# A change to a kernel

A Trainium2 kernel in raw Bass. Each change is traced through the code before it is run; then its result is given, and at the end why.

## The inputs

From the reference program:

~~~python
kernel_name = 'mk_gnn_resnorm_d1_gnn_r8_119b18'
_drawn_inputs = setup_inputs
def setup_inputs(seed: int=0):
    np.random.seed(seed)
    _w = jnp.asarray
    def _rec_inputs():
        import jax
        import jax.numpy as jnp
        _gk = jax.random.key(seed)
        x = -0.0003713 + 1 * jax.random.normal(jax.random.fold_in(_gk, 1), (12500, 128), jnp.float32)
        _s = jax.random.randint(jax.random.fold_in(_gk, 2), (100000,), 0, 12500, jnp.int32)
        _d = jax.random.randint(jax.random.fold_in(_gk, 3), (100000,), 0, 12500, jnp.int32)
        _loop = jnp.arange(12500, dtype=jnp.int32)
        src = jnp.concatenate([_s, _d, _loop])
        dst = jnp.concatenate([_d, _s, _loop])
        _o = jnp.argsort(dst, stable=True)
        src = src[_o]
        dst = dst[_o]
        edge_type_8 = jax.random.randint(jax.random.fold_in(_gk, 12), (212500,), 0, 8, jnp.int32)
        return (x, src, dst, edge_type_8)
    x, src, dst, edge_type_8 = _rec_inputs()
    def _L0_gnn_setup():
        import jax, jax.numpy as jnp
        import numpy as np
        N_NODES = 12500
        N_EDGES = 75000
        HID = 128
        N_ETYPES = 8
        key = jax.random.key(seed)
        ks = jax.random.split(key, 10)
        s = 1.0 / np.sqrt(HID)
        return {'h': jax.random.normal(ks[0], (N_NODES, HID), dtype=jnp.float32), 'edge_index': jax.random.randint(ks[1], (2, N_EDGES), 0, N_NODES, dtype=jnp.int64), 'edge_type': jax.random.randint(ks[2], (N_EDGES,), 0, N_ETYPES, dtype=jnp.int64), 'message_W': jax.random.uniform(ks[3], (N_ETYPES, HID, HID), jnp.float32, -s, s), 'message_b': jax.random.uniform(ks[4], (N_ETYPES, HID), jnp.float32, -s, s), 'gru_w_ih': jax.random.uniform(ks[5], (3 * HID, HID), jnp.float32, -s, s), 'gru_w_hh': jax.random.uniform(ks[6], (3 * HID, HID), jnp.float32, -s, s), 'gru_b_ih': jax.random.uniform(ks[7], (3 * HID,), jnp.float32, -s, s), 'gru_b_hh': jax.random.uniform(ks[8], (3 * HID,), jnp.float32, -s, s)}
    _L0_gnn_all = _L0_gnn_setup()
    _L0_gnn_in = {k: v for k, v in _L0_gnn_all.items() if k in ('message_W', 'message_b', 'gru_w_ih', 'gru_w_hh', 'gru_b_ih', 'gru_b_hh')}
    del _L0_gnn_all
    return {'x': x, 'src': src, 'dst': dst, 'edge_type_8': edge_type_8, 'L0_gnn_message_W': _L0_gnn_in['message_W'], 'L0_gnn_message_b': _L0_gnn_in['message_b'], 'L0_gnn_gru_w_ih': _L0_gnn_in['gru_w_ih'], 'L0_gnn_gru_w_hh': _L0_gnn_in['gru_w_hh'], 'L0_gnn_gru_b_ih': _L0_gnn_in['gru_b_ih'], 'L0_gnn_gru_b_hh': _L0_gnn_in['gru_b_hh']}
def setup_inputs(seed=0):
    import zlib
    import numpy as np
    out = dict(_drawn_inputs(seed))
    spreads = {}
    factors = {'L0_gnn_gru_b_ih': 4.308, 'L0_gnn_gru_b_hh': 5.666}
    for name, (base, spread) in spreads.items():
        noise = np.random.default_rng([zlib.crc32(name.encode()), seed]).standard_normal(out[name].shape)
        drawn = base * np.exp(spread * noise) if base else spread * noise
        out[name] = jnp.asarray(drawn.astype(out[name].dtype))
    for name, factor in factors.items():
        out[name] = (out[name] * factor).astype(out[name].dtype)
    return out
~~~

## The kernel

This version passes the check below. Parts that the changes do not touch are left out, as marked.

~~~python
from contextlib import ExitStack
import concourse.bass as bass
from concourse import mybir
P = 128
F32 = mybir.dt.float32
BF16 = mybir.dt.bfloat16
I32 = mybir.dt.int32
ALU = mybir.AluOpType
ACT = mybir.ActivationFunctionType
AX = mybir.AxisListType.X
EPS = 1e-5
NEWTON = 3
def gnn_kernel(nc, x, src, dst, etype, w_msg, b_msg, w_ih, w_hh, b_ih, b_hh, out):
    ds = bass.ds
    NODES, HID = x.shape
# ... lines 16 to 18 left out
    NODE_TILES = -(-NODES // P)
    ROUND = -(-TILES // NODE_TILES)
    GROUPS = (6, 6, 5)
    START = (0, 6, 12)
    SPAN = 16
    WINDOW = 64
    LAG = 2
    LAST = TILES - (NODE_TILES - 1) * ROUND
    LAST_GROUPS = 2
    assert sum(GROUPS) == ROUND and LAST == GROUPS[0] + GROUPS[1] and HID == P
    BLOCKS = -(-TILES // P)
# ... lines 30 to 34 left out
    NODE_LAST = NODES - (NODE_TILES - 1) * P
    GATE = 3 * HID
# ... lines 37 to 39 left out
    PARTS = 3
    acc = nc.dram_tensor("message_rows", (ACC_ROWS, HID), F32, kind="Internal").ap()
    ctx = ExitStack()
    with ctx:
        def sb(name, shape, dt=F32):
            return ctx.enter_context(nc.sbuf_tensor(name, shape, dt))
        def pb(name):
            return ctx.enter_context(nc.psum_tensor(name, [P, 512], F32))
        def sem(name):
            return ctx.enter_context(nc.semaphore(name))
        dst_rows = sb("dst_rows", [P, BLOCKS, P], I32)
        src_rows = sb("src_rows", [P, BLOCKS, P], I32)
        type_rows = sb("type_rows", [P, BLOCKS, P], I32)
        src_f = sb("src_f", [P, BLOCKS, P])
# ... lines 54 to 59 left out
        first_dst = sb("first_dst", [1, ROW], I32)
        offset = sb("offset", [1, ROW], I32)
        round_dst = sb("round_dst", [NODE_TILES, ROUND], I32)
        round_off = sb("round_off", [NODE_TILES, ROUND])
        round_rise = sb("round_rise", [NODE_TILES, ROUND])
        bound = sb("bound", [1, NODE_TILES], I32)
# ... lines 66 to 70 left out
        fits = sb("fits", [1, 1], I32)
        ident = sb("ident", [P, P])
# ... lines 73 to 75 left out
        iota_i = sb("iota_i", [P, SPAN], I32)
        iota_f = sb("iota_f", [P, SPAN])
        spare_i = sb("spare_i", [P, 1], I32)
        spare_f = sb("spare_f", [P, 1])
        w_type = sb("w_type", [P, TYPES, HID])
        b_type = sb("b_type", [P, HID])
        b_wide = sb("b_wide", [P, TYPES * HID])
        w_ih_rows = sb("w_ih_rows", [P, 3, HID])
        w_hh_rows = sb("w_hh_rows", [P, 3, HID])
        w_ih_T = sb("w_ih_T", [P, GATE])
        w_hh_T = sb("w_hh_T", [P, GATE])
        bi_row = sb("bi_row", [1, GATE])
        bh_row = sb("bh_row", [1, GATE])
# ... lines 89 to 91 left out
        bias_parts = sb("bias_parts", [P, 512], BF16)
        rows012 = sb("rows012", [P, P], BF16)
        zeros_f = sb("zeros_f", [P, 512])
        idx = sb("idx", [P, ROUND], I32)
        rows = sb("rows", [P, ROUND, HID])
        rest = [sb(f"rest{c}", [P, n, HID]) for c, n in enumerate(GROUPS)]
        parts = [sb(f"parts{c}", [P, n, PARTS, HID], BF16) for c, n in enumerate(GROUPS)]
        node_mask = [sb(f"node_mask{c}", [P, n, SPAN], BF16) for c, n in enumerate(GROUPS)]
        type_mask = [sb(f"type_mask{c}", [P, n, P], BF16) for c, n in enumerate(GROUPS)]
        onehot = [sb(f"onehot{c}", [P, n, SPAN, TYPES], BF16) for c, n in enumerate(GROUPS)]
# ... lines 102 to 127 stand in the diff
        g_idx = sb("g_idx", [P, 1], I32)
        g_col = sb("g_col", [P, 1])
        g_wide = g_square[0]
        g_types = sb("g_types", [P, TYPES])
        g_rows = sb("g_rows", [P, HID])
# ... lines 133 to 138 left out
        g_row = sb("g_row", [P, 1], I32)
        g_msg = g_square[4]
        g_sum = g_square[5]
        g_acc = sb("g_acc", [P, HID])
# ... lines 143 to 150 stand in the diff
        src_in = sem("src_in")
        type_in = sem("type_in")
        weights_in = sem("weights_in")
        consts = sem("consts")
# ... lines 155 to 158 left out
        src0_turned = sem("src0_turned")
# ... lines 160 to 169 left out
        turned_copied = sem("turned_copied")
        bad_ready = sem("bad_ready")
        bad_summed = sem("bad_summed")
        fits_ready = sem("fits_ready")
        gathered = [sem(f"gathered{k}") for k in range(ROUND)]
        hi_ready = [sem(f"hi_ready{c}") for c in range(3)]
        rest_ready = [sem(f"rest_ready{c}") for c in range(3)]
# ... lines 177 to 182 left out
        tiles_done = [sem(f"tiles_done{c}") for c in range(3)]
        sums_read = [sem(f"sums_read{c}") for c in range(3)]
        sums_copied = [sem(f"sums_copied{c}") for c in range(3)]
        applied = sem("applied")
        window_added = [sem(f"window_added{c}") for c in range(2)]
        added = sem("added")
        x_in = sem("x_in")
        x_kept = sem("x_kept")
        xt_ready = sem("xt_ready")
        xt_copied = sem("xt_copied")
        messages_copied = sem("messages_copied")
        gates_ready = sem("gates_ready")
        rz_ready = sem("rz_ready")
        rh_ready = sem("rh_ready")
        pre_ready = sem("pre_ready")
        n_ready = sem("n_ready")
        d_ready = sem("d_ready")
        zd_ready = sem("zd_ready")
        h_ready = sem("h_ready")
        y_ready = sem("y_ready")
        stats_ready = sem("stats_ready")
        mv_ready = sem("mv_ready")
        root_step = [sem(f"root_step{n}") for n in range(3 + 3 * NEWTON)]
        out_ready = sem("out_ready")
        out_stored = sem("out_stored")
# ... lines 208 to 220 left out
        g_sum_copied = sem("g_sum_copied")
        g_added = sem("g_added")
        g_acc_in = sem("g_acc_in")
        g_acc_turned = sem("g_acc_turned")
# ... lines 225 to 230 stand in the diff
        def load_flag(engine):
            engine.wait_ge(fits_ready, 1)
            return nc.values_load(fits[0:1, 0:1], engines=[engine.engine], min_val=0, max_val=1,
# ... lines 234 to 239 stand in the diff
            for r in range(LAG + 2):
                body(r, False)
            with engine.Fori(LAG + 2, NODE_TILES - 2) as r:
# ... lines 243 to 249 left out
        def wait_used(engine, semaphore, count):
            if not (isinstance(count, int) and count == 0):
                engine.wait_ge(semaphore, count)
        @block.sync
        def _(sp):
            def load_rows(tile, values, done):
                whole = (BLOCKS - 1) * P * P
                sp.dma_start(tile[:, 1:BLOCKS - 1, :],
                             values[P * P:whole].rearrange("(b p e) -> p b e", p=P, e=P)).then_inc(done, 16)
                sp.dma_start(tile[0:FULL, BLOCKS - 1, :],
                             values[whole:whole + FULL * P].rearrange("(p e) -> p e", e=P)).then_inc(done, 16)
                sp.dma_start(tile[FULL:FULL + 1, BLOCKS - 1, 0:REST],
                             values[EDGES - REST:EDGES].rearrange("(p e) -> p e", p=1)).then_inc(done, 16)
            sp.dma_start(src_rows[:, 0, :], src[0:P * P].rearrange("(p e) -> p e", e=P)).then_inc(src0_in, 16)
            sp.dma_start(dst_rows[:, 0, :], dst[0:P * P].rearrange("(p e) -> p e", e=P)).then_inc(dst_in, 16)
            sp.wait_ge(filled, N_FILLED)
            load_rows(dst_rows, dst, dst_in)
            load_rows(src_rows, src, src_in)
            sp.dma_start(type_rows[:, 0, :], etype[0:P * P].rearrange("(p e) -> p e", e=P)).then_inc(type_in, 16)
            load_rows(type_rows, etype, type_in)
            sp.wait_ge(zeroed, N_ZEROED)
            sp.dma_start(w_ih_rows[:, :, :], w_ih.rearrange("(a p) h -> p a h", p=P)).then_inc(weights_in, 16)
            sp.dma_start(w_hh_rows[:, :, :], w_hh.rearrange("(a p) h -> p a h", p=P)).then_inc(weights_in, 16)
            sp.dma_start(w_type[:, :, :], w_msg.rearrange("t h d -> h t d")).then_inc(weights_in, 16)
            sp.dma_start(b_type[0:TYPES, :], b_msg).then_inc(weights_in, 16)
# ... lines 275 to 287 stand in the diff
                    sp.dma_start(bias_parts[n:n + 1, :], bias_part[n][0:1, :]).then_inc(bias_in, 16)
# ... lines 289 to 308 stand in the diff
            nc.gpsimd.memset(ones[:], 1.0).then_inc(consts, 1)
            nc.gpsimd.iota(iota_i[:], pattern=[[1, SPAN]], base=0, channel_multiplier=0).then_inc(consts, 1)
            nc.gpsimd.iota(bound[:], pattern=[[P, NODE_TILES]], base=-P * (LAG - 1),
# ... lines 312 to 314 left out
            nc.gpsimd.affine_select(out=ident[:], in_=ident[:], compare_op=ALU.not_equal, fill=1.0, base=0,
# ... lines 316 to 318 left out
            def gather_group(due, c):
                pool.wait_ge(idx_ready[c], due)
                for k in range(START[c], START[c] + GROUPS[c]):
                    nc.gpsimd.indirect_dma_start(
                        out=rows[:, k, :], out_offset=None, in_=x[:, :],
                        in_offset=bass.IndirectOffsetOnAxis(ap=idx[:, k:k + 1], axis=0),
                    ).then_inc(gathered[k], 16)
            nc.gpsimd.memset(messages_T[:, 0:ZERO_A], 0.0).then_inc(messages_zero, 1)
# ... lines 327 to 329 left out
            with pool.If(flag):
                with pool.Fori(2, NODE_TILES) as due:
                    for c in range(3):
                        pool.wait_ge(fits_ready, 1)
# ... lines 334 to 336 left out
            with pool.Else():
                pool.wait_ge(messages_zero, N_MESSAGES_ZERO)
                nc.gpsimd.dma_start(acc.rearrange("(p r) d -> p (r d)", p=P), messages_T[:, :]).then_inc(g_added, 16)
                pool.wait_ge(g_added, 16)
                with pool.Fori(1, TILES + 1) as due:
                    pool.wait_ge(fits_ready, 1)
# ... lines 343 to 347 left out
                    pool.wait_ge(fits_ready, 1)
                    pool.wait_ge(g_sum_copied, due)
                    nc.gpsimd.indirect_dma_start(
                        out=acc[:, :], out_offset=bass.IndirectOffsetOnAxis(ap=g_row[:, 0:1], axis=0),
                        in_=g_sum[:, :], in_offset=None, compute_op=ALU.add,
                    ).then_inc(g_added, 16)
                    pool.wait_ge(g_added, (due + 1) * 16)
        @block.scalar
        def _(act):
            act.wait_ge(src0_in, 16)
# ... lines 358 to 364 stand in the diff
                act.dma_start(first_dst[0:1, 0:TILES],
                              dst[0:EDGES:P].rearrange("(p e) -> p e", p=1)).then_inc(first_in, 16)
                lot = (NODE_TILES - 2) * ROUND * P
# ... lines 368 to 374 left out
            nc.scalar.activation(src_f[:, 1:BLOCKS, :], src_rows[:, 1:BLOCKS, :], ACT.Copy).then_inc(src_f_ready, 1)
            def next_indices(r, c):
                a = r * ROUND + START[c]
                nc.scalar.activation(idx[:, START[c]:START[c] + GROUPS[c]], src_T[:, ds(a, GROUPS[c])],
                                     ACT.Copy).then_inc(idx_ready[c], 1)
            def hi_part(r, c):
                for k in range(START[c], START[c] + GROUPS[c]):
                    act.wait_ge(gathered[k], (r + 1) * 16)
                wait_used(act, tiles_done[c], r)
                nc.scalar.activation(parts[c][:, :, 0, :], rows[:, START[c]:START[c] + GROUPS[c], :],
                                     ACT.Copy).then_inc(hi_ready[c], 1)
            def mid_part(r, c, more):
                act.wait_ge(rest_ready[c], r + 1)
                nc.scalar.activation(parts[c][:, :, 1, :], rest[c][:, :, :], ACT.Copy).then_inc(mid_ready[c], 1)
                if more:
                    next_indices(r + 1, c)
            def copy_turned(first, last):
                for n in range(first, last):
                    a, b0, nb = TURNS[n]
                    act.wait_ge(turned, n + 1)
                    nc.scalar.activation((src_T, rel_T, type_T)[a][:, b0 * P:(b0 + nb) * P],
                                         agg[n % 3][:, 0:nb * P], ACT.Copy).then_inc(turned_copied, 1)
# ... lines 397 to 399 left out
            nc.scalar.activation(type_f[:, :, :], type_rows[:, :, :], ACT.Copy).then_inc(type_f_ready, 1)
            hi_part(0, 0)
            copy_turned(per_index, per_index + 2)
            act.wait_ge(turned_copied, 1)
            mid_part(0, 0, True)
# ... lines 405 to 411 stand in the diff
            nc.scalar.activation(messages_T[:, ZERO_A:ZERO_B].rearrange("p (n w) -> p n w", w=P),
                                 zeros_f[:, 0:P].unsqueeze(1).broadcast_to([P, (ZERO_B - ZERO_A) // P, P]),
                                 ACT.Copy).then_inc(messages_zero, 1)
            def zero_banks(c):
                nc.scalar.activation(agg[c][:, :], zeros_f[:, :], ACT.Copy)
                return nc.scalar.activation(cnt[c % 2][:, 0:WINDOW], zeros_f[:, 0:WINDOW], ACT.Copy)
            def copy_sums(r, c):
                act.wait_ge(tiles_done[c], r + 1)
                wait_used(act, applied, r)
                nc.scalar.activation(sums[:, :, c, :],
                                     agg[c][:, :].rearrange("p (n t) -> p t n", t=TYPES), ACT.Copy)
                nc.scalar.activation(counts[:, c, :], cnt[c % 2][:, 0:WINDOW], ACT.Copy).then_inc(sums_read[c], 1)
# ... lines 424 to 443 stand in the diff
                finish_rz(j)
                finish_n(j)
            def round_(r, last):
                def more(c):
                    return not last and (c < LAST_GROUPS or not isinstance(r, int) or r + 1 < NODE_TILES - 1)
# ... lines 449 to 453 left out
                if since(r, LAG + 1):
                    finish_rz(r - LAG - 1)
                if since(r, 1):
                    mid_part(r, 1, more(1))
                if since(r, LAG + 1):
                    finish_n(r - LAG - 1)
# ... lines 460 to 463 left out
                if since(r, LAG):
                    finish_copies(r - LAG, (added, r))
                if not last:
                    mid_part(r, 2, more(2))
                if since(r, LAG):
                    keep_x(r - LAG)
            flag = load_flag(act)
            with act.If(flag):
                act.wait_ge(turned_copied, len(TURNS))
                zero_banks(0)
                zero_banks(1)
                nc.scalar.activation(agg[2][:, :], zeros_f[:, :], ACT.Copy).then_inc(banks_zero, 1)
# ... lines 476 to 483 stand in the diff
                    act.wait_ge(g_turned, n + 1)
                    nc.scalar.activation(g_dst_T[:, n * 512:n * 512 + nb * P], agg[n % 3][:, 0:nb * P],
                                         ACT.Copy).then_inc(g_turned_copied, 1)
                with act.Fori(0, TILES) as i:
                    act.wait_ge(g_xt_ready, i + 1)
                    nc.scalar.activation(g_rows_T[:, :], agg[0][:, 0:P], ACT.Copy).then_inc(g_xt_copied, 1)
                    act.wait_ge(g_sum_ready, i + 1)
                    nc.scalar.activation(g_sum[:, :], msg[:, 0:HID], ACT.Copy).then_inc(g_sum_copied, 1)
                with act.Fori(0, NODE_TILES) as j:
                    act.wait_ge(g_acc_turned, j + 1)
                    nc.scalar.activation(messages_T[:, ds(j * P, P)], agg[0][:, 0:P], ACT.Copy).then_inc(g_acc_copied, 1)
                each_node_tile(act, lambda j: finish(j, (g_acc_copied, NODE_TILES)))
        @block.vector
        def _(dve):
            steps = [0]
            def step(ins):
# ... lines 500 to 510 left out
            nc.vector.memset(bias_parts[:], 0.0).then_inc(zeroed, 1)
# ... lines 512 to 514 left out
            step(nc.vector.memset(row0[:], 0.0))
            nc.vector.memset(row0[0:1, :], 1.0).then_inc(zeroed, 1)
            step(nc.vector.memset(rows012[:], 0.0))
            nc.vector.memset(rows012[0:PARTS, :], 1.0).then_inc(zeroed, 1)
            step(nc.vector.memset(extremes[:], 0.0))
            nc.vector.memset(messages_T[:, ZERO_B:ACC_ROWS], 0.0).then_inc(messages_zero, 1)
            def check_spans():
                dve.wait_ge(dst_in, 64)
                nc.vector.tensor_tensor(rel_f[:, :, :], dst_rows[:, :, :],
                                        dst_rows[:, :, 0:1].broadcast_to([P, BLOCKS, P]), ALU.subtract).then_inc(rel_ready, 1)
# ... lines 525 to 531 left out
                step(last)
                nc.vector.tensor_scalar(bad[:, 0:3], extremes[:, 0:3], float(SPAN - 1), None, ALU.is_gt)
# ... lines 534 to 552 left out
            def decide():
                dve.wait_ge(bad_summed, 1)
                step(nc.vector.tensor_reduce(bad_sum[0:1, 0:1], cnt[0][0:1, 0:10], AX, ALU.add))
                nc.vector.tensor_scalar(fits[0:1, 0:1], bad_sum[0:1, 0:1], 0.5, None, ALU.is_lt).then_inc(fits_ready, 1)
# ... lines 557 to 563 left out
            def split_bias():
# ... lines 565 to 574 left out
                bias_step(nc.vector.tensor_tensor(bias_rest[0:1, :], gate_bias[0:1, :], bias_part[0][0:1, :], ALU.subtract))
                bias_step(nc.vector.tensor_copy(bias_part[1][0:1, :], bias_rest[0:1, :]))
                nc.vector.tensor_tensor(bias_part[2][0:1, :], bias_rest[0:1, :], bias_part[1][0:1, :],
                                        ALU.subtract).then_inc(bias_split, 1)
            def rest_part(r, c):
                dve.wait_ge(hi_ready[c], r + 1)
                wait_used(dve, lo_ready[c], r)
                nc.vector.tensor_tensor(rest[c][:, :, :], rows[:, START[c]:START[c] + GROUPS[c], :],
                                        parts[c][:, :, 0, :], ALU.subtract).then_inc(rest_ready[c], 1)
            def lo_part(r, c):
                dve.wait_ge(mid_ready[c], r + 1)
                nc.vector.tensor_tensor(parts[c][:, :, 2, :], rest[c][:, :, :],
                                        parts[c][:, :, 1, :], ALU.subtract).then_inc(lo_ready[c], 1)
# ... lines 588 to 593 left out
            step(nc.vector.tensor_copy(spare_f[:, :], spare_i[:, :]))
# ... lines 595 to 597 left out
            def masks(r, c):
                n, a = GROUPS[c], r * ROUND + START[c]
                wait_used(dve, tiles_done[c], r)
                nc.vector.tensor_tensor(
                    node_mask[c][:, :, :], rel_T[:, ds(a, n)].unsqueeze(2).broadcast_to([P, n, SPAN]),
                    iota_f[:, :].unsqueeze(1).broadcast_to([P, n, SPAN]), ALU.is_equal).then_inc(node_mask_ready[c], 1)
                nc.vector.tensor_tensor(
                    type_mask[c][:, :, 0:TYPES], type_T[:, ds(a, n)].unsqueeze(2).broadcast_to([P, n, TYPES]),
# ... lines 606 to 609 left out
                nc.vector.tensor_tensor(
                    onehot[c][:, :, :, :], node_mask[c][:, :, :].unsqueeze(3).broadcast_to([P, n, SPAN, TYPES]),
                    type_mask[c][:, :, 0:TYPES].unsqueeze(2).broadcast_to([P, n, SPAN, TYPES]),
                    ALU.mult).then_inc(onehot_ready[c], 1)
            def add_messages(r, groups=3):
                nodes = [nc.values_load(first_dst[0:1, ds(r * ROUND + START[c], 1)], engines=[dve.engine],
                                        min_val=0, max_val=NODES - 1,
                                        skip_runtime_bounds_check_because="a dst of a real edge")
                         for c in range(groups)]
                dve.wait_ge(applied, r + 1)
                for c, node in enumerate(nodes):
                    ins = nc.vector.tensor_tensor(messages_T[:, ds(node, WINDOW)], messages_T[:, ds(node, WINDOW)],
                                                  msg[:, c * WINDOW:(c + 1) * WINDOW], ALU.add)
                    if c < groups - 1:
# ... lines 624 to 670 stand in the diff
            def round_(r, last):
                if since(r, 1):
                    rest_part(r, 0)
                    masks(r, 1)
                    lo_part(r, 0)
                    rest_part(r, 1)
                if since(r, LAG + 1):
                    finish_pre(r - LAG - 1)
# ... lines 679 to 682 left out
                if since(r, 1):
                    add_messages(r - 1)
                if since(r, LAG + 1):
                    finish_out(r - LAG - 1)
# ... lines 687 to 692 left out
            flag = load_flag(dve)
            with dve.If(flag):
                dve.wait_ge(turned_copied, len(TURNS))
                for c in range(3):
# ... lines 697 to 707 stand in the diff
                split_bias()
                dve.wait_ge(g_turned_copied, 4)
                STEPS = 6 + TYPES
                with dve.Fori(0, TILES) as i:
# ... lines 712 to 717 left out
                    nc.vector.tensor_copy(g_idx[:, :], src_T[:, ds(i, 1)]).then_inc(g_idx_ready, 1)
                    g(nc.vector.tensor_copy(g_col[:, :], g_dst_T[:, ds(i, 1)]))
                    nc.vector.tensor_copy(g_wide[:, :], g_col[:, 0:1].broadcast_to([P, P])).then_inc(g_wide_ready, 1)
                    g(nc.vector.tensor_tensor(g_types[:, :], type_T[:, ds(i, 1)].broadcast_to([P, TYPES]),
                                              iota_f[:, 0:TYPES], ALU.is_equal))
                    dve.wait_ge(g_xt_ready, i + 1)
                    g(nc.vector.tensor_scalar(g_same[:, :], agg[1][:, 0:P], g_col[:, 0:1], None, ALU.is_equal))
                    g(nc.vector.tensor_tensor(g_before[:, :], g_same[:, :], earlier[:, :], ALU.mult))
                    g(nc.vector.tensor_reduce(g_n[:, :], g_before[:, :], AX, ALU.add))
                    nc.vector.tensor_scalar(g_first[:, :], g_n[:, :], 0.5, None, ALU.is_lt)
                    g(nc.vector.tensor_tensor(g_rise[:, :], g_col[:, :], spare_f[:, :], ALU.subtract))
                    nc.vector.scalar_tensor_tensor(out=g_row[:, :], in0=g_rise[:, :], scalar=g_first[:, 0:1],
                                                   in1=spare_f[:, :], op0=ALU.mult, op1=ALU.add)
                    dve.wait_ge(g_prod_ready, i + 1)
                    g(nc.vector.tensor_scalar(g_msg[:, :], agg[2][:, 0:HID], g_types[:, 0:1], None, ALU.mult))
                    for t in range(1, TYPES):
                        bank = agg[2] if t < 4 else cnt[0]
                        ins = nc.vector.scalar_tensor_tensor(
                            out=g_msg[:, :], in0=bank[:, t % 4 * HID:(t % 4 + 1) * HID], scalar=g_types[:, t:t + 1],
                            in1=g_msg[:, :], op0=ALU.mult, op1=ALU.add)
# ... lines 738 to 740 left out
                    assert done[0] + 1 == STEPS
                    dve.wait_ge(g_step, (i + 1) * STEPS)
                    nc.vector.tensor_copy(g_types[:, 0:1], g_n[:, 0:1]).then_inc(g_msg_ready, 1)
                each_node_tile(dve, finish)
        @block.tensor
# ... lines 746 to 752 stand in the diff
                pe.wait_ge((src_f_ready, rel_ready, type_f_ready)[a], 1)
                for b in range(nb):
                    last = nc.tensor.transpose(agg[n % 3][:, b * P:(b + 1) * P],
                                               (src_f, rel_f, type_f)[a][:, b0 + b, :], ident[:, :])
                last.then_inc(turned, 1)
                if n == 3:
# ... lines 759 to 765 stand in the diff
            pe.wait_ge(turned_copied, len(TURNS) + 2)
            pe.wait_ge(zeroed, N_ZEROED)
            pe.wait_ge(offset_ready, 1)
            def sum_tiles(r, c):
                n, a = GROUPS[c], r * ROUND + START[c]
                counts_bank = cnt[c % 2]
                _, offs = nc.values_load_multi_w_load_instructions(
                    offset[0:1, ds(a, n)], engines=[pe.engine], min_val=0, max_val=WINDOW - SPAN,
                    skip_runtime_bounds_check_because="checked on the chip before this path is taken")
                if isinstance(r, int) and r == 0:
# ... lines 776 to 784 left out
                for k in range(n):
                    nc.tensor.matmul(counts_bank[:, ds(offs[k], SPAN)], type_mask[c][:, k, :], node_mask[c][:, k, :],
                                     start=False, stop=True, skip_group_check=True)
                    for part in range(PARTS):
                        last = nc.tensor.matmul(agg[c][:, ds(offs[k] * TYPES, SPAN * TYPES)],
                                                parts[c][:, k, part, :],
# ... lines 791 to 793 left out
            def apply_weights(r, groups=3):
                pe.wait_ge(sums_copied[groups - 1], r + 1)
                wait_used(pe, added, r)
                out_cols = msg[:, 0:groups * WINDOW]
                nc.tensor.matmul(out_cols, b_type[:, :], counts[:, 0:groups, :].rearrange("p c n -> p (c n)"),
                                 start=True, stop=False)
                for t in range(TYPES):
                    last = nc.tensor.matmul(out_cols, w_type[:, t, :], sums[:, t, 0:groups, :].rearrange("p c n -> p (c n)"),
# ... lines 802 to 820 stand in the diff
            def round_(r, last):
                if since(r, 1):
                    apply_weights(r - 1)
                if since(r, LAG):
                    turn_x(r - LAG)
# ... lines 826 to 829 left out
                if since(r, LAG):
                    make_gates(r - LAG)
            flag = load_flag(pe)
# ... lines 833 to 840 stand in the diff
                    if n == 3:
                        pe.wait_ge(g_turned_copied, 1)
                    for b in range(4 * n, min(4 * n + 4, BLOCKS)):
                        last = nc.tensor.transpose(agg[n % 3][:, (b % 4) * P:(b % 4 + 1) * P], rel_f[:, b, :], ident[:, :])
                    last.then_inc(g_turned, 1)
                pe.wait_ge(g_turned_copied, 4)
                with pe.Fori(0, TILES) as i:
                    pe.wait_ge(g_wide_ready, i + 1)
                    nc.tensor.transpose(agg[1][:, 0:P], g_wide[:, :], ident[:, :])
                    pe.wait_ge(g_gathered, (i + 1) * 16)
                    nc.tensor.transpose(agg[0][:, 0:P], g_rows[:, :], ident[:, :]).then_inc(g_xt_ready, 1)
                    pe.wait_ge(g_xt_copied, i + 1)
                    for h, bank in enumerate((agg[2], cnt[0])):
                        cols = slice(h * 4 * HID, (h + 1) * 4 * HID)
                        nc.tensor.matmul(bank[:, :], row0[:, :], b_wide[:, cols], start=True, stop=False)
                        last = nc.tensor.matmul(bank[:, :], g_rows_T[:, :],
# ... lines 857 to 860 left out
                    nc.tensor.matmul(msg[:, 0:HID], g_same[:, :], g_msg[:, :], start=True, stop=True).then_inc(g_sum_ready, 1)
                def turn_acc(j):
                    pe.wait_ge(g_acc_in, (j + 1) * 16)
                    wait_used(pe, g_acc_copied, j)
                    nc.tensor.transpose(agg[0][:, 0:P], g_acc[:, :], ident[:, :]).then_inc(g_acc_turned, 1)
                each_node_tile(pe, turn_acc)
                pe.wait_ge(g_acc_copied, NODE_TILES)
                each_node_tile(pe, finish)
# ... lines 869 to 885 left out
~~~

## The check

Each version is built for the chip and then run in the instruction-level simulator with its race detector on. The run must end, and the outputs must be finite and agree with the reference within bounds. A version can fail by a data race, a semaphore race, a deadlock, NaN or inf, wrong values, a read of memory that it has not written, or a refusal by the build. The simulator fills memory that was never written with NaN and refuses most reads of bytes that still belong to an earlier tile.

## Change 1, to the kernel above

~~~diff
--- before.py
+++ after.py
@@ -102,26 +102,33 @@
         sums = sb("sums", [P, TYPES, 3, WINDOW])
         counts = sb("counts", [P, 3, WINDOW])
         messages_T = sb("messages_T", [P, ACC_ROWS])
-        x_next = sb("x_next", [P, HID])
-        x_tile = sb("x_tile", [P, HID])
-        x_T = sb("x_T", [P, P])
-        messages = sb("messages", [P, P])
-        rz = sb("rz", [P, 2 * HID])
-        t_rh = sb("t_rh", [P, HID])
-        t_pre = sb("t_pre", [P, HID])
-        t_n = sb("t_n", [P, HID])
-        t_d = sb("t_d", [P, HID])
-        t_zd = sb("t_zd", [P, HID])
-        t_h = sb("t_h", [P, HID])
-        t_y = sb("t_y", [P, HID])
-        stats = sb("stats", [P, nc.vector.BN_STATS_DIM])
-        mean_var = sb("mean_var", [P, nc.vector.BN_AGGR_DIM])
-        var_eps = sb("var_eps", [P, 1])
-        half_bits = sb("half_bits", [P, 1], I32)
-        root_a = sb("root_a", [P, 1])
-        root_b = sb("root_b", [P, 1])
-        rstd = sb("rstd", [P, 1])
-        out_tile = sb("out_tile", [P, HID])
+        def squares(tile, n):
+            return [tile[:, k * P:(k + 1) * P] for k in range(n)]
+        free = (squares(rows[:, START[2]:, :].rearrange("p n d -> p (n d)"), GROUPS[2])
+                + squares(rest[2][:, :, :].rearrange("p n d -> p (n d)"), GROUPS[2])
+                + squares(parts[2][:, :, :, :].rearrange("p n a d -> p (n a d)").bitcast(F32), 3))
+        x_next = [sb("x_next", [P, HID]), free[0]]
+        x_tile = [sb("x_tile", [P, HID]), free[0]]
+        x_T = [sb("x_T", [P, P]), free[1]]
+        messages = [sb("messages", [P, P]), free[2]]
+        out_tile = [sb("out_tile", [P, HID]), free[3]]
+        t_y = [sb("t_y", [P, HID]), free[4]]
+        rz = [sb("rz", [P, 2 * HID]), rest[2][:, 0:2, :].rearrange("p n d -> p (n d)")]
+        t_rh = [sb("t_rh", [P, HID]), free[7]]
+        t_pre = [sb("t_pre", [P, HID]), free[8]]
+        t_n = [sb("t_n", [P, HID]), free[9]]
+        t_d = [sb("t_d", [P, HID]), free[10]]
+        t_zd = [sb("t_zd", [P, HID]), free[11]]
+        t_h = [sb("t_h", [P, HID]), free[12]]
+        def two(name, cols, dt=F32):
+            return [sb(f"{name}{s}", [P, cols], dt) for s in range(2)]
+        stats = two("stats", nc.vector.BN_STATS_DIM)
+        mean_var = two("mean_var", nc.vector.BN_AGGR_DIM)
+        var_eps = two("var_eps", 1)
+        half_bits = two("half_bits", 1, I32)
+        root_a = two("root_a", 1)
+        root_b = two("root_b", 1)
+        rstd = two("rstd", 1)
         g_dst_T = src_f[:, :, :].rearrange("p b e -> p (b e)")
         g_square = [onehot[c][:, :, :, :].rearrange("p n s t -> p (n s t)").bitcast(F32)[:, k * P:(k + 1) * P]
                     for c in range(2) for k in range(3)]
@@ -143,8 +150,8 @@
         agg = [pb(f"agg{c}") for c in range(3)]
         cnt = [pb(f"cnt{c}") for c in range(2)]
         msg = pb("msg")
-        gates = pb("gates")
-        xt = pb("xt")
+        gates = [pb("gates"), agg[2]]
+        xt = [pb("xt"), cnt[1]]
         filled = sem("filled")
         dst_in = sem("dst_in")
         first_in = sem("first_in")
@@ -225,6 +232,8 @@
         g_acc_copied = sem("g_acc_copied")
         block = ctx.enter_context(nc.Block())
         TURNS = [(a, b0, min(4, BLOCKS - b0)) for a in range(3) for b0 in range(0, BLOCKS, 4)]
+        PAIR = (NODE_TILES - 2, NODE_TILES - 1)
+        assert LAG == 2
         N_FILLED = 5
         N_CONSTS = 6
         N_ZEROED = 5
@@ -234,6 +243,8 @@
                                   skip_runtime_bounds_check_because="it is a product of comparisons")
         def groups_of(last):
             return range(LAST_GROUPS if last else 3)
+        def of(j):
+            return int(isinstance(j, int) and j == NODE_TILES - 1)
         def since(r, first):
             return not isinstance(r, int) or r >= first
         def each_round(engine, body):
@@ -275,13 +286,13 @@
             sp.dma_start(b_wide[0:1, :], b_msg.rearrange("(o t) d -> o (t d)", o=1)).then_inc(weights_in, 16)
             sp.dma_start(bi_row[0:1, :], b_ih.rearrange("(o n) -> o n", o=1)).then_inc(weights_in, 16)
             sp.dma_start(bh_row[0:1, :], b_hh.rearrange("(o n) -> o n", o=1)).then_inc(weights_in, 16)
-            def load_x(j, n=P):
-                wait_used(sp, x_kept, j)
-                sp.dma_start(x_next[0:n, :], x[ds(j * P, n), :]).then_inc(x_in, 16)
-            def store_out(j, n=P):
+            def load_x(j, n=P, own=False):
+                wait_used(sp, x_kept, 0 if own else j)
+                sp.dma_start(x_next[own][0:n, :], x[ds(j * P, n), :]).then_inc(x_in, 16)
+            def store_out(j, n=P, own=False):
                 sp.wait_ge(out_ready, j + 1)
-                sp.dma_start(out[ds(j * P, n), :], out_tile[0:n, :]).then_inc(out_stored, 16)
-            def node_tiles():
+                sp.dma_start(out[ds(j * P, n), :], out_tile[own][0:n, :]).then_inc(out_stored, 16)
+            def node_tiles(own):
                 load_x(0)
                 sp.wait_ge(bias_split, 1)
                 for n in range(PARTS):
@@ -289,20 +300,22 @@
                 with sp.Fori(0, NODE_TILES - 2) as j:
                     load_x(j + 1)
                     store_out(j)
-                load_x(NODE_TILES - 1, NODE_LAST)
+                if own:
+                    sp.wait_ge(rest_ready[2], NODE_TILES - 1)
+                load_x(NODE_TILES - 1, NODE_LAST, own)
                 store_out(NODE_TILES - 2)
-                store_out(NODE_TILES - 1, NODE_LAST)
+                store_out(NODE_TILES - 1, NODE_LAST, own)
                 sp.wait_ge(out_stored, 16 * NODE_TILES)
             flag = load_flag(sp)
             with sp.If(flag):
-                node_tiles()
+                node_tiles(own=True)
             with sp.Else():
                 sp.wait_ge(g_added, 16 * (TILES + 1))
                 def load_acc(j):
                     wait_used(sp, g_acc_copied, j)
                     sp.dma_start(g_acc[:, :], acc[ds(j * P, P), :]).then_inc(g_acc_in, 16)
                 each_node_tile(sp, load_acc)
-                node_tiles()
+                node_tiles(own=False)
         @block.gpsimd
         def _(pool):
             nc.gpsimd.memset(ident[:], 0.0).then_inc(consts, 1)
@@ -358,7 +371,7 @@
             nc.scalar.activation(src_f[:, 0, :], src_rows[:, 0, :], ACT.Copy).then_inc(src0_f_ready, 1)
             act.wait_ge(src0_turned, 1)
             for c in range(3):
-                nc.scalar.activation(idx[:, START[c]:START[c] + GROUPS[c]], xt[:, START[c]:START[c] + GROUPS[c]],
+                nc.scalar.activation(idx[:, START[c]:START[c] + GROUPS[c]], xt[0][:, START[c]:START[c] + GROUPS[c]],
                                      ACT.Copy).then_inc(idx_ready[c], 1)
             with nc.allow_non_contiguous_dma(reason="the first dst of every edge tile, once"):
                 act.wait_ge(filled, N_FILLED)
@@ -405,7 +418,7 @@
             copy_turned(per_index + 2, len(TURNS))
             hi_part(0, 1)
             act.wait_ge(turned, len(TURNS) + 2)
-            nc.scalar.activation(w_ih_T[:, :], gates[:, 0:GATE], ACT.Copy).then_inc(turned_copied, 1)
+            nc.scalar.activation(w_ih_T[:, :], gates[0][:, 0:GATE], ACT.Copy).then_inc(turned_copied, 1)
             nc.scalar.activation(w_hh_T[:, :], msg[:, 0:GATE], ACT.Copy).then_inc(turned_copied, 1)
             mid_part(0, 1, True)
             act.wait_ge(zeroed, 1)
@@ -424,20 +437,24 @@
                 act.wait_ge(sums_read[c], r + 1)
                 zero_banks(c).then_inc(sums_copied[c], 1)
             def finish_copies(j, nodes_added):
+                s = of(j)
                 act.wait_ge(xt_ready, j + 1)
-                wait_used(act, gates_ready, j)
-                nc.scalar.activation(x_T[:, :], xt[:, 0:P], ACT.Copy).then_inc(xt_copied, 1)
+                if not s:
+                    wait_used(act, gates_ready, j)
+                nc.scalar.activation(x_T[s][:, :], xt[s][:, 0:P], ACT.Copy).then_inc(xt_copied, 1)
                 act.wait_ge(*nodes_added)
-                nc.scalar.activation(messages[:, :], messages_T[:, ds(j * P, P)], ACT.Copy).then_inc(messages_copied, 1)
+                nc.scalar.activation(messages[s][:, :], messages_T[:, ds(j * P, P)], ACT.Copy).then_inc(messages_copied, 1)
             def keep_x(j):
                 wait_used(act, out_ready, j)
-                nc.scalar.activation(x_tile[:, :], x_next[:, :], ACT.Copy).then_inc(x_kept, 1)
+                nc.scalar.activation(x_tile[0][:, :], x_next[0][:, :], ACT.Copy).then_inc(x_kept, 1)
             def finish_rz(j):
+                s = of(j)
                 act.wait_ge(gates_ready, j + 1)
-                nc.scalar.activation(rz[:, :], gates[:, 0:2 * HID], ACT.Sigmoid).then_inc(rz_ready, 1)
+                nc.scalar.activation(rz[s][:, :], gates[s][:, 0:2 * HID], ACT.Sigmoid).then_inc(rz_ready, 1)
             def finish_n(j):
+                s = of(j)
                 act.wait_ge(pre_ready, j + 1)
-                nc.scalar.activation(t_n[:, :], t_pre[:, :], ACT.Tanh).then_inc(n_ready, 1)
+                nc.scalar.activation(t_n[s][:, :], t_pre[s][:, :], ACT.Tanh).then_inc(n_ready, 1)
             def finish(j, nodes_added):
                 finish_copies(j, nodes_added)
                 keep_x(j)
@@ -476,8 +493,13 @@
                 each_round(act, round_)
                 finish_rz(NODE_TILES - LAG - 1)
                 finish_n(NODE_TILES - LAG - 1)
-                for j in range(NODE_TILES - LAG, NODE_TILES):
-                    finish(j, (added, NODE_TILES))
+                for j in PAIR:
+                    finish_copies(j, (added, NODE_TILES))
+                keep_x(PAIR[0])
+                for j in PAIR:
+                    finish_rz(j)
+                for j in PAIR:
+                    finish_n(j)
             with act.Else():
                 for n in range(4):
                     nb = min(4, BLOCKS - 4 * n)
@@ -624,47 +646,75 @@
                         ins.then_inc(window_added[c], 1)
                         dve.wait_ge(window_added[c], r + 1)
                 ins.then_inc(added, 1)
-            def inverse_root(j):
-                nc.vector.tensor_scalar(var_eps[:, :], mean_var[:, 1:2], EPS, None, ALU.add).then_inc(root_step[0], 1)
-                dve.wait_ge(root_step[0], j + 1)
-                nc.vector.tensor_scalar(half_bits[:, :], var_eps[:, :].bitcast(I32), 1, None,
-                                        ALU.logical_shift_right).then_inc(root_step[1], 1)
-                dve.wait_ge(root_step[1], j + 1)
-                nc.vector.tensor_scalar(rstd[:, :].bitcast(I32), half_bits[:, :], -1.0, float(0x5F3759DF),
-                                        ALU.mult, ALU.add).then_inc(root_step[2], 1)
-                dve.wait_ge(root_step[2], j + 1)
-                for n in range(NEWTON):
-                    nc.vector.scalar_tensor_tensor(out=root_a[:, :], in0=rstd[:, :], scalar=rstd[:, 0:1], in1=var_eps[:, :],
-                                                   op0=ALU.mult, op1=ALU.mult).then_inc(root_step[3 + 3 * n], 1)
-                    dve.wait_ge(root_step[3 + 3 * n], j + 1)
-                    nc.vector.tensor_scalar(root_b[:, :], root_a[:, :], -0.5, 1.5, ALU.mult, ALU.add).then_inc(root_step[4 + 3 * n], 1)
-                    dve.wait_ge(root_step[4 + 3 * n], j + 1)
-                    nc.vector.tensor_tensor(rstd[:, :], rstd[:, :], root_b[:, :], ALU.mult).then_inc(root_step[5 + 3 * n], 1)
-                    dve.wait_ge(root_step[5 + 3 * n], j + 1)
-            def finish_pre(j):
-                dve.wait_ge(rz_ready, j + 1)
-                nc.vector.tensor_tensor(t_rh[:, :], rz[:, 0:HID], gates[:, 3 * HID:4 * HID], ALU.mult).then_inc(rh_ready, 1)
-                dve.wait_ge(rh_ready, j + 1)
-                nc.vector.tensor_tensor(t_pre[:, :], t_rh[:, :], gates[:, 2 * HID:3 * HID], ALU.add).then_inc(pre_ready, 1)
-            def finish_out(j):
-                dve.wait_ge(n_ready, j + 1)
-                nc.vector.tensor_tensor(t_d[:, :], x_tile[:, :], t_n[:, :], ALU.subtract).then_inc(d_ready, 1)
-                dve.wait_ge(d_ready, j + 1)
-                nc.vector.tensor_tensor(t_zd[:, :], t_d[:, :], rz[:, HID:2 * HID], ALU.mult).then_inc(zd_ready, 1)
-                dve.wait_ge(zd_ready, j + 1)
-                nc.vector.tensor_tensor(t_h[:, :], t_zd[:, :], t_n[:, :], ALU.add).then_inc(h_ready, 1)
-                dve.wait_ge(h_ready, j + 1)
-                nc.vector.tensor_tensor(t_y[:, :], t_h[:, :], x_tile[:, :], ALU.add).then_inc(y_ready, 1)
-                dve.wait_ge(y_ready, j + 1)
-                nc.vector.bn_stats(stats[:, :], t_y[:, :]).then_inc(stats_ready, 1)
-                dve.wait_ge(fits_ready, 1)
-                dve.wait_ge(stats_ready, j + 1)
-                nc.vector.bn_aggr(mean_var[:, :], stats[:, :]).then_inc(mv_ready, 1)
-                dve.wait_ge(mv_ready, j + 1)
-                inverse_root(j)
-                wait_used(dve, out_stored, j * 16)
-                nc.vector.tensor_scalar(out_tile[:, :], t_y[:, :], mean_var[:, 0:1], rstd[:, 0:1],
-                                        ALU.subtract, ALU.mult).then_inc(out_ready, 1)
+            def newton_start(j, step):
+                s = of(j)
+                if step == 0:
+                    return nc.vector.tensor_scalar(var_eps[s][:, :], mean_var[s][:, 1:2], EPS, None, ALU.add)
+                if step == 1:
+                    return nc.vector.tensor_scalar(half_bits[s][:, :], var_eps[s][:, :].bitcast(I32), 1, None,
+                                                   ALU.logical_shift_right)
+                return nc.vector.tensor_scalar(rstd[s][:, :].bitcast(I32), half_bits[s][:, :], -1.0, float(0x5F3759DF),
+                                               ALU.mult, ALU.add)
+            def newton_step(j, step):
+                s = of(j)
+                if step == 0:
+                    return nc.vector.scalar_tensor_tensor(out=root_a[s][:, :], in0=rstd[s][:, :], scalar=rstd[s][:, 0:1],
+                                                          in1=var_eps[s][:, :], op0=ALU.mult, op1=ALU.mult)
+                if step == 1:
+                    return nc.vector.tensor_scalar(root_b[s][:, :], root_a[s][:, :], -0.5, 1.5, ALU.mult, ALU.add)
+                return nc.vector.tensor_tensor(rstd[s][:, :], rstd[s][:, :], root_b[s][:, :], ALU.mult)
+            def inverse_root(js):
+                for n in range(3 + 3 * NEWTON):
+                    for j in js:
+                        if n > 0:
+                            dve.wait_ge(root_step[n - 1], j + 1)
+                        (newton_start if n < 3 else newton_step)(j, n % 3).then_inc(root_step[n], 1)
+            def finish_pre(*js):
+                for j in js:
+                    s = of(j)
+                    dve.wait_ge(rz_ready, j + 1)
+                    nc.vector.tensor_tensor(t_rh[s][:, :], rz[s][:, 0:HID], gates[s][:, 3 * HID:4 * HID],
+                                            ALU.mult).then_inc(rh_ready, 1)
+                for j in js:
+                    s = of(j)
+                    dve.wait_ge(rh_ready, j + 1)
+                    nc.vector.tensor_tensor(t_pre[s][:, :], t_rh[s][:, :], gates[s][:, 2 * HID:3 * HID],
+                                            ALU.add).then_inc(pre_ready, 1)
+            def finish_out(*js):
+                for j in js:
+                    s = of(j)
+                    dve.wait_ge(n_ready, j + 1)
+                    nc.vector.tensor_tensor(t_d[s][:, :], x_tile[s][:, :], t_n[s][:, :], ALU.subtract).then_inc(d_ready, 1)
+                for j in js:
+                    s = of(j)
+                    dve.wait_ge(d_ready, j + 1)
+                    nc.vector.tensor_tensor(t_zd[s][:, :], t_d[s][:, :], rz[s][:, HID:2 * HID], ALU.mult).then_inc(zd_ready, 1)
+                for j in js:
+                    s = of(j)
+                    dve.wait_ge(zd_ready, j + 1)
+                    nc.vector.tensor_tensor(t_h[s][:, :], t_zd[s][:, :], t_n[s][:, :], ALU.add).then_inc(h_ready, 1)
+                for j in js:
+                    s = of(j)
+                    dve.wait_ge(h_ready, j + 1)
+                    nc.vector.tensor_tensor(t_y[s][:, :], t_h[s][:, :], x_tile[s][:, :], ALU.add).then_inc(y_ready, 1)
+                for j in js:
+                    s = of(j)
+                    dve.wait_ge(y_ready, j + 1)
+                    nc.vector.bn_stats(stats[s][:, :], t_y[s][:, :]).then_inc(stats_ready, 1)
+                for j in js:
+                    s = of(j)
+                    dve.wait_ge(fits_ready, 1)
+                    dve.wait_ge(stats_ready, j + 1)
+                    nc.vector.bn_aggr(mean_var[s][:, :], stats[s][:, :]).then_inc(mv_ready, 1)
+                dve.wait_ge(mv_ready, js[-1] + 1)
+                inverse_root(js)
+                for j in js:
+                    s = of(j)
+                    dve.wait_ge(root_step[2 + 3 * NEWTON], j + 1)
+                    if not s:
+                        wait_used(dve, out_stored, j * 16)
+                    nc.vector.tensor_scalar(out_tile[s][:, :], t_y[s][:, :], mean_var[s][:, 0:1], rstd[s][:, 0:1],
+                                            ALU.subtract, ALU.mult).then_inc(out_ready, 1)
             def finish(j):
                 finish_pre(j)
                 finish_out(j)
@@ -697,11 +747,11 @@
                     masks(0, c)
                 dve.wait_ge(messages_zero, N_MESSAGES_ZERO)
                 each_round(dve, round_)
-                add_messages(NODE_TILES - 1, LAST_GROUPS)
                 finish_pre(NODE_TILES - LAG - 1)
                 finish_out(NODE_TILES - LAG - 1)
-                for j in range(NODE_TILES - LAG, NODE_TILES):
-                    finish(j)
+                add_messages(NODE_TILES - 1, LAST_GROUPS)
+                finish_pre(*PAIR)
+                finish_out(*PAIR)
             with dve.Else():
                 dve.wait_ge(turned_copied, len(TURNS))
                 nc.vector.tensor_copy(rel_f[:, :, :], dst_rows[:, :, :]).then_inc(g_dst_f, 1)
@@ -746,7 +796,7 @@
         def _(pe):
             pe.wait_ge(consts, N_CONSTS)
             pe.wait_ge(src0_f_ready, 1)
-            nc.tensor.transpose(xt[:, 0:P], src_f[:, 0, :], ident[:, :]).then_inc(src0_turned, 1)
+            nc.tensor.transpose(xt[0][:, 0:P], src_f[:, 0, :], ident[:, :]).then_inc(src0_turned, 1)
             for n, (a, b0, nb) in enumerate(TURNS):
                 if n >= 3:
                     pe.wait_ge(turned_copied, n - 2)
@@ -759,7 +809,7 @@
                     pe.wait_ge(bad_ready, 1)
                     nc.tensor.matmul(cnt[0][:, 0:10], ones[:, :], bad[:, :], start=True, stop=True).then_inc(bad_summed, 1)
             pe.wait_ge(weights_in, 7 * 16)
-            for bank, w in ((gates, w_ih_rows), (msg, w_hh_rows)):
+            for bank, w in ((gates[0], w_ih_rows), (msg, w_hh_rows)):
                 for a in range(3):
                     last = nc.tensor.transpose(bank[:, a * P:(a + 1) * P], w[:, a, :], ident[:, :])
                 last.then_inc(turned, 1)
@@ -802,19 +852,24 @@
                                             start=False, stop=t == TYPES - 1)
                 last.then_inc(applied, 1)
             def turn_x(j):
+                s = of(j)
                 pe.wait_ge(x_in, (j + 1) * 16)
-                wait_used(pe, xt_copied, j)
-                nc.tensor.transpose(xt[:, 0:P], x_next[:, :], ident[:, :]).then_inc(xt_ready, 1)
+                if not s:
+                    wait_used(pe, xt_copied, j)
+                nc.tensor.transpose(xt[s][:, 0:P], x_next[s][:, :], ident[:, :]).then_inc(xt_ready, 1)
             def make_gates(j):
-                wait_used(pe, pre_ready, j)
+                s = of(j)
+                if not s:
+                    wait_used(pe, pre_ready, j)
                 if isinstance(j, int) and j == 0:
                     pe.wait_ge(bias_in, PARTS * 16)
-                nc.tensor.matmul(gates[:, :], rows012[:, :], bias_parts[:, :], start=True, stop=False)
+                out_cols = gates[s]
+                nc.tensor.matmul(out_cols[:, :], rows012[:, :], bias_parts[:, :], start=True, stop=False)
                 pe.wait_ge(xt_copied, j + 1)
-                nc.tensor.matmul(gates[:, 0:2 * HID], x_T[:, :], w_hh_T[:, 0:2 * HID], start=False, stop=False)
-                nc.tensor.matmul(gates[:, 3 * HID:4 * HID], x_T[:, :], w_hh_T[:, 2 * HID:GATE], start=False, stop=False)
+                nc.tensor.matmul(out_cols[:, 0:2 * HID], x_T[s][:, :], w_hh_T[:, 0:2 * HID], start=False, stop=False)
+                nc.tensor.matmul(out_cols[:, 3 * HID:4 * HID], x_T[s][:, :], w_hh_T[:, 2 * HID:GATE], start=False, stop=False)
                 pe.wait_ge(messages_copied, j + 1)
-                nc.tensor.matmul(gates[:, 0:GATE], messages[:, :], w_ih_T[:, :], start=False, stop=True).then_inc(gates_ready, 1)
+                nc.tensor.matmul(out_cols[:, 0:GATE], messages[s][:, :], w_ih_T[:, :], start=False, stop=True).then_inc(gates_ready, 1)
             def finish(j):
                 turn_x(j)
                 make_gates(j)
@@ -833,8 +888,10 @@
             with pe.If(flag):
                 each_round(pe, round_)
                 apply_weights(NODE_TILES - 1, LAST_GROUPS)
-                for j in range(NODE_TILES - LAG, NODE_TILES):
-                    finish(j)
+                for j in PAIR:
+                    turn_x(j)
+                for j in PAIR:
+                    make_gates(j)
             with pe.Else():
                 pe.wait_ge(g_dst_f, 1)
                 for n in range(4):
~~~

### Trace

1. The hunks in order.
 - SBUF: the finish tiles become pairs. Slot 1 aliases `free`, made of squares of `rows[:, 12:17]`, `rest[2]` and `parts[2]` viewed as F32. The small statistics get two tiles each.
 - PSUM: `gates = [pb("gates"), agg[2]]` and `xt = [pb("xt"), cnt[1]]`. Two banks fewer are not needed and none is added.
 - Helpers: `PAIR`, `of(j)`.
 - SP: `load_x`/`store_out` take `own`; a wait on `rest_ready[2]` precedes the last load, and its wait on `x_kept` goes.
 - ACT: `idx` and `w_ih_T` read slot 0; `finish_copies`, `finish_rz`, `finish_n` use `s`; the tail handles the pair together.
 - DVE: Newton steps, `finish_pre` and `finish_out` are interleaved over `js`; `add_messages(97)` moves behind `finish_out(95)`.
 - PE: `turn_x` and `make_gates` use `s`, and the tail turns both tiles, then makes both gates.

2. Sizes. NODES = 12500 gives NODE_TILES = 98 and NODE_LAST = 84. EDGES = 212500 gives TILES = 1661, ROUND = 17 and LAST = 12. So PAIR = (96, 97), and group 2 runs in rounds 0..96 only.

3. Are the slices in bounds? `free[0..4]` are five squares of `rows`, `free[5..9]` five of `rest[2]`. `parts[2]` holds 5*3*128 = 1920 bf16, or 960 F32 per partition, and three squares take 384. `rz[1]` covers `free[5]` and `free[6]`; `t_rh` starts at `free[7]`. No two live slot-1 tiles overlap apart from `x_next[1]` and `x_tile[1]`, which are meant to be the same bytes. The bounds hold, and SBUF use falls.

4. Can the load into `free[0]` hit live `rows`? SP runs `sp.wait_ge(rest_ready[2], NODE_TILES - 1)`, that is 97. The 97th increment is `rest_part(96, 2)`, which itself waited on `hi_ready[2]`, and `hi_part` waited on every `gathered[k]`. Both readers and the gather writers are behind the load. Partitions 84..127 keep gathered x rows, which are finite, and the full-height transpose reads them in order through the same chain.

5. Is `rest[2]` or `parts[2]` still read when slot 1 is written? ACT writes `rz[1]` after `gates_ready` 98. PE issued that after `apply_weights(96)`, which waits `sums_copied[2]` >= 97, and that follows `tiles_done[2]` 97, whose matmuls use the low part, the last reader of `rest[2]`. The DVE writes of `t_d[1]` into `parts[2]` come later still. No overlap.

6. PSUM. `turn_x(97)` writes `cnt[1]` after PE waited `sums_copied[1]` >= 98 in `apply_weights(97, 2)`; its increment is on `zero_banks(1)`'s write of `cnt[1]`. `agg[2]` was last zeroed for round 96, covered by `sums_copied[2]` >= 97. Both first writes use a fresh transpose or `start=True`. Ordered, and the banks are legal for PE, ACT and DVE.

7. Deadlock through the moved `add_messages(97)`? `finish_pre(95)` needs `rz_ready` 96, which ACT gives right after `each_round`. Those rounds need at most `added` 97, supplied by `add_messages(96)` in DVE's round 97. `finish_copies(96)` needs `added` 98 and comes after `finish_n(95)`. PE's `apply_weights(97)` needs `added` 97. No cycle is visible. The bodies of ACT's rounds are partly left out.

8. Slot-0 reuse for j = 96. `finish_copies(96)` waits `gates_ready` 96 before writing `x_T[0]` and `messages[0]`. `keep_x(96)` waits `out_ready` 96, so tile 95's readers of `x_tile[0]`, `rz[0]` and `t_n[0]` are finished before the new writes that follow in ACT's order. `make_gates(96)` waits `pre_ready` 96. `finish_out` for 96 waits `out_stored` 96*16, before which only stores 0..95 can have been issued, since store 96 needs `out_ready` 97.

9. Newton. One engine increments each `root_step[n]`, tile 96 then tile 97, and waits use 97 and 98. `mv_ready` is waited at 98 for both. VectorE is a strict FIFO, so the 97th increment is tile 96's. Operands read after waits match their writers.

10. `x_in`. Before, `load_x(97)` waited `x_kept` >= 97, which requires `keep_x(96)`, which follows `xt_ready` 97, which follows PE's wait `x_in` >= 97*16. Load 96 had landed before load 97 was issued. The new line is `wait_used(sp, x_kept, 0 if own else j)`, which emits nothing for own. What orders load 97 behind load 96 now?

11. Walk SP. The loop's last trip, j = 95: `load_x(96)` waits `x_kept` 96 and starts, bringing `x_in` from 96*16 = 1536 towards 1552. Then `store_out(95)` waits `out_ready` 96. Then `rest_ready[2]` 97, then `load_x(97)` starts, towards 1568. `out_ready` 96 comes from `finish_out(95)`, fed by `n_ready` 96, `gates_ready` 96 and x tile 95. `rest_ready[2]` 97 depends on gathers. Neither chain contains a wait on `x_in` >= 1552. The first such wait is PE's `turn_x(96)`, and SP waits on nothing behind it before issuing load 97.

12. So both loads may be in flight on `x_in`. PE executes `pe.wait_ge(x_in, (j + 1) * 16)` with j = 96, value 1552. Load 97's up to sixteen increments can fill that count while load 96 is incomplete. The Trainium skill's DMA page describes this case: two DMAs in flight on one semaphore let an intermediate wait pass early, and completion is not FIFO per issuing engine. Being both on SP closes nothing. `turn_x(96)` would then read `x_next[0]` while load 96 still writes it.

13. Do other shared DMA counters show the same? Stores 96 and 97 may both be in flight on `out_stored`, but the only later wait is the total, 98*16. `turn_x(97)` waits 1568, also the total. Only the 1552 wait is intermediate.

14. Weighing. Aliases, banks and single-engine counters are ordered. The fault is the removed `x_kept` wait: the wait at 1552 can be met by either load's increments. In simulated time load 96 probably lands first, so values would likely be right, but no ordering proves it and the race detector judges order. The data race on `x_next[0]` is its consequence, and the semaphore is met first. The forecast is a semaphore race on `x_in`.

Verdict before the run: it fails with a semaphore race (chance of passing: 14 in 100).

### Result

The version failed with a semaphore race.

~~~text
SemaphoreRace: SP (I-110) increments semaphore 180:x_in from 1552 to 1568 and is not ordered after PE (I-4165)'s wait for it >= 1552, which can be met by SP (I-98) (incremented it to 1552) and also by this update: on hardware the wait may pass after either.
~~~

## Trying a fix

Steps 10 to 12 found this fault. In the message I-98 is load 96, which brings x_in to 1552. I-110 is load 97, going on to 1568, and I-4165 is the wait in turn_x(96). A repair must order load 97 behind load 96's completion.

~~~diff
--- before.py
+++ after.py
@@ -303,4 +303,5 @@
                 if own:
                     sp.wait_ge(rest_ready[2], NODE_TILES - 1)
+                    sp.wait_ge(x_in, 16 * (NODE_TILES - 1))
                 load_x(NODE_TILES - 1, NODE_LAST, own)
                 store_out(NODE_TILES - 2)
~~~

SP now waits for x_in at 97 * 16 = 1552 before it issues load 97, so that load's increments follow all those that turn_x(96) counts. Load 96 is already issued and needs nothing later from SP, so no cycle arises, and the separate slot stays. The remaining risk is a fault hidden in the aliased tiles, the interleaved pair, or the left-out each_node_tile, which likely keeps j symbolic. The printed chains look ordered, so a pass is favoured. Chance of passing: 87 in 100.

The patched version passed the check.

The pass confirms that the added wait removes the reported race and that no further fault lay behind it on the inputs checked; the patched version was not run on a chip. The patch cures the fault and keeps the second slot. It gives up the overlap of loads 96 and 97. The try said that a repair must order load 97 behind load 96's completion, which is too strict: a semaphore of its own for load 97, on which `turn_x(97)` would wait, would leave `x_in` to load 96 and let both loads overlap. That `each_node_tile` keeps `j` symbolic was a guess at left-out lines. The reported race needs `own=True`, so the run took the `If` path, and the pass says nothing of the `Else` path, where that guess matters.

## Why change 1 failed

The deciding rule comes from the Trainium skill's DMA page: two DMAs in flight on one semaphore can satisfy an intermediate wait early, with stale data seen on trn2. Before the change, the last load's wait on `x_kept` kept the two loads apart. A chip could be harmed too, by PE transposing `x_next[0]` before load 96 has fully landed. Not run on a chip.

The trace in hindsight. The forecast was right, and steps 10 to 12 decided it.

Step 3 is false in "SBUF use falls". Every slot-0 tile keeps its own `sb` allocation, slot 1 only aliases old bytes, and seven small tiles are doubled, so use rises slightly.

The result confirms step 11's claim that nothing orders load 97 after the 1552 wait. The patched version keeps the aliases, the bank sharing and the moved `add_messages`, so steps 4 to 9 hide no fault that the check finds. Step 7 rested partly on left-out round bodies. Step 14's "load 96 probably lands first" was a guess; the message bears it out for simulated time, since I-110 increments `x_in` from the 1552 to which I-98 had brought it.

To carry over. When a buffer gets a second slot and a load's reuse wait is dropped, check whether that wait also kept two DMAs on one semaphore apart. Look for any consumer that waits for less than their combined total.
